# Per-expert loading of W1 in two batches on the SP queue, and an earlier Vector step for the low part of the transposed second layer norm

A Trainium2 kernel in raw Bass, reviewed for correctness before it was run.

## The reference

~~~python
import numpy as np
import jax
import jax.numpy as jnp
def _softmax(x, axis=-1):
    return jax.nn.softmax(x, axis=axis)
def _gelu(x):
    return jax.nn.gelu(x, approximate=True)
def _silu(x):
    return jax.nn.silu(x)
def _sigmoid(x):
    return jax.nn.sigmoid(x)
def _layernorm(x, axis=-1, eps=1e-05):
    m = jnp.mean(x, axis=axis, keepdims=True)
    v = jnp.var(x, axis=axis, keepdims=True)
    return (x - m) / jnp.sqrt(v + eps)
def _scatter_add(tgt, idx, src, axis=0):
    return tgt.at[idx].add(src)
def _segment_sum(src, seg, n):
    return jax.ops.segment_sum(src, seg, n)
kernel_name = 'mk_xattn_ffn_d1_seqx_r8_addac0'
def setup_inputs(seed: int=0):
    np.random.seed(seed)
    _w = jnp.asarray
    def _rec_inputs():
        import jax
        import jax.numpy as jnp
        _rk = jax.random.key(seed)
        x = -0.0002928 + 1 * jax.random.normal(jax.random.fold_in(_rk, 1), (16, 256, 128), jnp.float32)
        _lenS = 256 - jax.random.randint(jax.random.fold_in(_rk, 7), (16,), 0, max(1, 256 // 4) + 1, jnp.int32)
        _lenS2 = 64 - jax.random.randint(jax.random.fold_in(_rk, 8), (16,), 0, max(1, 64 // 4) + 1, jnp.int32)
        _ctx_1024P = jax.random.normal(jax.random.fold_in(_rk, 11), (16, 16, 128), jnp.float32)
        _ctx_1024c = jax.random.dirichlet(jax.random.fold_in(_rk, 511), 0.3 * jnp.ones((16,), jnp.float32), (16, 64))
        _ctx_1024t = jnp.einsum('bsk,bkd->bsd', _ctx_1024c, _ctx_1024P)
        _ctx_1024t = _ctx_1024t * jax.lax.rsqrt(jnp.mean(jnp.square(_ctx_1024t)) + 1e-12) * 0.953939
        ctx_1024 = -1.39393e-06 + 0.999914 * (_ctx_1024t + 0.3 * jax.random.normal(jax.random.fold_in(_rk, 611), (16, 64, 128), jnp.float32))
        return (x, ctx_1024)
    x, ctx_1024 = _rec_inputs()
    def _L0_xattn_setup():
        import jax, jax.numpy as jnp
        import numpy as np
        EMBED_DIM = 128
        NUM_HEADS = 16
        HEAD_DIM = EMBED_DIM // NUM_HEADS
        B, NQ, K = (2, 256, 256)
        key = jax.random.key(seed)
        ks = jax.random.split(key, 11)
        s = 1.0 / np.sqrt(EMBED_DIM)
        return {'Q_input': jax.random.normal(ks[0], (B, NQ, EMBED_DIM), jnp.float32), 'K_input': jax.random.normal(ks[1], (B, K, EMBED_DIM), jnp.float32), 'V_input': jax.random.normal(ks[2], (B, K, EMBED_DIM), jnp.float32), 'Wq': jax.random.normal(ks[3], (EMBED_DIM, EMBED_DIM), jnp.float32) * s, 'bq': jnp.zeros((EMBED_DIM,), jnp.float32), 'Wk': jax.random.normal(ks[4], (EMBED_DIM, EMBED_DIM), jnp.float32) * s, 'bk': jnp.zeros((EMBED_DIM,), jnp.float32), 'Wv': jax.random.normal(ks[5], (EMBED_DIM, EMBED_DIM), jnp.float32) * s, 'bv': jnp.zeros((EMBED_DIM,), jnp.float32), 'Wo': jax.random.normal(ks[6], (EMBED_DIM, EMBED_DIM), jnp.float32) * s, 'bo': jnp.zeros((EMBED_DIM,), jnp.float32)}
    _L0_xattn_all = _L0_xattn_setup()
    _L0_xattn_in = {k: v for k, v in _L0_xattn_all.items() if k in ('Wq', 'bq', 'Wk', 'bk', 'Wv', 'bv', 'Wo', 'bo')}
    del _L0_xattn_all
    def _L0_ffn_setup():
        import jax, jax.numpy as jnp
        import numpy as np
        D_MODEL = 128
        D_FF = 512
        NUM_EXPERTS = 8
        B, N = (16, 128)
        key = jax.random.key(seed)
        ks = jax.random.split(key, 7)
        s_in = 1.0 / np.sqrt(D_MODEL)
        s_ff = 1.0 / np.sqrt(D_FF)
        return {'x': jax.random.normal(ks[0], (B, N, D_MODEL), dtype=jnp.float32), 'Wr': jax.random.uniform(ks[1], (D_MODEL, NUM_EXPERTS), jnp.float32, -s_in, s_in), 'br': jax.random.uniform(ks[2], (NUM_EXPERTS,), jnp.float32, -s_in, s_in), 'W1': jax.random.uniform(ks[3], (NUM_EXPERTS, D_MODEL, D_FF), jnp.float32, -s_in, s_in), 'b1': jax.random.uniform(ks[4], (NUM_EXPERTS, D_FF), jnp.float32, -s_in, s_in), 'W2': jax.random.uniform(ks[5], (NUM_EXPERTS, D_FF, D_MODEL), jnp.float32, -s_ff, s_ff), 'b2': jax.random.uniform(ks[6], (NUM_EXPERTS, D_MODEL), jnp.float32, -s_ff, s_ff)}
    _L0_ffn_all = _L0_ffn_setup()
    _L0_ffn_in = {k: v for k, v in _L0_ffn_all.items() if k in ('Wr', 'br', 'W1', 'b1', 'W2', 'b2')}
    del _L0_ffn_all
    return {'x': x, 'ctx_1024': ctx_1024, 'L0_xattn_Wq': _L0_xattn_in['Wq'], 'L0_xattn_bq': _L0_xattn_in['bq'], 'L0_xattn_Wk': _L0_xattn_in['Wk'], 'L0_xattn_bk': _L0_xattn_in['bk'], 'L0_xattn_Wv': _L0_xattn_in['Wv'], 'L0_xattn_bv': _L0_xattn_in['bv'], 'L0_xattn_Wo': _L0_xattn_in['Wo'], 'L0_xattn_bo': _L0_xattn_in['bo'], 'L0_ffn_Wr': _L0_ffn_in['Wr'], 'L0_ffn_br': _L0_ffn_in['br'], 'L0_ffn_W1': _L0_ffn_in['W1'], 'L0_ffn_b1': _L0_ffn_in['b1'], 'L0_ffn_W2': _L0_ffn_in['W2'], 'L0_ffn_b2': _L0_ffn_in['b2']}
def reference(x, ctx_1024, L0_xattn_Wq, L0_xattn_bq, L0_xattn_Wk, L0_xattn_bk, L0_xattn_Wv, L0_xattn_bv, L0_xattn_Wo, L0_xattn_bo, L0_ffn_Wr, L0_ffn_br, L0_ffn_W1, L0_ffn_b1, L0_ffn_W2, L0_ffn_b2):
    import jax
    import jax.numpy as jnp
    def _L0_xattn_ref(Q_input, K_input, V_input, Wq, bq, Wk, bk, Wv, bv, Wo, bo):
        import jax, jax.numpy as jnp
        import numpy as np
        EMBED_DIM = 128
        NUM_HEADS = 16
        HEAD_DIM = EMBED_DIM // NUM_HEADS
        B, NQ, K = (2, 256, 256)
        b, n_q, _ = Q_input.shape
        k = K_input.shape[1]
        Q = Q_input @ Wq.T + bq
        Kp = K_input @ Wk.T + bk
        V = V_input @ Wv.T + bv
        Q = Q.reshape(b, n_q, NUM_HEADS, HEAD_DIM).transpose(0, 2, 1, 3)
        Kp = Kp.reshape(b, k, NUM_HEADS, HEAD_DIM).transpose(0, 2, 1, 3)
        V = V.reshape(b, k, NUM_HEADS, HEAD_DIM).transpose(0, 2, 1, 3)
        scores = jnp.einsum('bhqd,bhkd->bhqk', Q, Kp) / jnp.sqrt(jnp.float32(HEAD_DIM))
        weights = jax.nn.softmax(scores, axis=-1)
        attn = jnp.einsum('bhqk,bhkd->bhqd', weights, V)
        attn = attn.transpose(0, 2, 1, 3).reshape(b, n_q, EMBED_DIM)
        return attn @ Wo.T + bo
    def _L0_ffn_ref(x, Wr, br, W1, b1, W2, b2):
        import jax, jax.numpy as jnp
        import numpy as np
        D_MODEL = 128
        D_FF = 512
        NUM_EXPERTS = 8
        B, N = (16, 128)
        scores = jnp.einsum('bh,he->be', x.mean(axis=1), Wr) + br
        top1 = jnp.argmax(scores, axis=-1)
        w1 = W1[top1]
        c1 = b1[top1]
        w2 = W2[top1]
        c2 = b2[top1]
        h = jax.nn.relu(jnp.einsum('bnh,bhf->bnf', x, w1) + c1[:, None, :])
        out = jnp.einsum('bnf,bfh->bnh', h, w2) + c2[:, None, :]
        return out
    x = x + _L0_xattn_ref(_layernorm(x, axis=-1), ctx_1024, ctx_1024, L0_xattn_Wq, L0_xattn_bq, L0_xattn_Wk, L0_xattn_bk, L0_xattn_Wv, L0_xattn_bv, L0_xattn_Wo, L0_xattn_bo)
    x = x + _L0_ffn_ref(_layernorm(x, axis=-1), L0_ffn_Wr, L0_ffn_br, L0_ffn_W1, L0_ffn_b1, L0_ffn_W2, L0_ffn_b2)
    return x
_drawn_inputs = setup_inputs
def setup_inputs(seed=0):
    import zlib
    import numpy as np
    out = dict(_drawn_inputs(seed))
    spreads = {'L0_xattn_bq': (0.0, 0.1),
     'L0_xattn_bk': (0.0, 0.8),
     'L0_xattn_bv': (0.0, 0.1),
     'L0_xattn_bo': (0.0, 0.1)}
    factors = {'L0_ffn_b1': 3.152}
    for name, (base, spread) in spreads.items():
        noise = np.random.default_rng([zlib.crc32(name.encode()), seed]).standard_normal(out[name].shape)
        drawn = base * np.exp(spread * noise) if base else spread * noise
        out[name] = jnp.asarray(drawn.astype(out[name].dtype))
    for name, factor in factors.items():
        out[name] = (out[name] * factor).astype(out[name].dtype)
    return out
~~~

## The kernel before

This version passed the check below.

Parts that the change does not touch are left out, as marked.

~~~python
import numpy as np
import concourse.bass as bass
from concourse import mybir
from contextlib import ExitStack
F32 = mybir.dt.float32
F32R = mybir.dt.float32r
U32 = mybir.dt.uint32
ALU = mybir.AluOpType
ACT = mybir.ActivationFunctionType
AX_X = mybir.AxisListType.X
P = 128
HEADS = 16
HG = 4
GROUPS = HEADS // HG
PARTS = 3
EPS = 1e-5
_WIDTHS = [("ident", P), ("wq_t", P), ("wk_t", P), ("wr", 8), ("bq_col", 1), ("bk_col", 1), ("k_mask", HG),
           ("v_mask", 64), ("head_sel", HEADS), ("wv_t", P), ("wo_t", P), ("bv_row", P), ("bo_row", P), ("br_row", 8)]
COL = {}
_at = 0
for _name, _w in _WIDTHS:
    COL[_name] = (_at, _at + _w)
    _at += _w
CONST_W = _at
FIRST_W = COL["wv_t"][0]
def xattn_moe_kernel(nc, x, ctx_t, consts, experts, out):
    B, TOK, D = x.shape
    KEYS = ctx_t.shape[2] // 2
    QT = TOK // P
    HD = D // HEADS
    FC = 4
    F = FC * P
    NE = experts.shape[0]
    GR = HG * HD
    SR = PARTS * GR
    MR = SR + HEADS
    GK = HG * KEYS
    PAIRS = HEADS // 2
    SCALE = 1.0 / float(np.sqrt(np.float32(HD)))
    assert D == P and QT == 2 and 2 * KEYS == P and SR == 96
    with ExitStack() as ctx:
        def sb(name, shape, dt=F32):
            return ctx.enter_context(nc.sbuf_tensor(name, shape, dt))
        def psum(name, shape):
            return ctx.enter_context(nc.psum_tensor(name, shape, F32))
        def sem(name):
            return ctx.enter_context(nc.semaphore(name))
# ... lines 48 to 81 left out
        xn2 = sb("xn2", [P, 2, QT, D])
        xn2_t = sb("xn2_t", [P, 2, 2, TOK], F32R)
        w1_all = sb("w1_all", [P, NE, 2, F], F32R)
        w1_parts = sb("w1_parts", [P, 2, 2, F], F32R)
        tok_sum = sb("tok_sum", [P, 2])
        route = sb("route", [1, NE])
        route_top = sb("route_top", [1, 8])
        expert_id = sb("expert_id", [1, 2, 8], U32)
        EW = FC + F + D
# ... lines 91 to 95 left out
        ps_q = psum("ps_q", [P, 2, TOK])
        ps_o = psum("ps_o", [P, 2, TOK])
        ps_ring = [psum(f"ps_ring{k}", [P, 2, TOK]) for k in range(3)]
        def const(name):
# ... lines 100 to 107 left out
        XLOADS = [0, 1, 4, 10, B]
        FIRST_B = B // 4
        POOL_EXPERTS = NE - 3
        KPIECES = [(0, FIRST_B, ps_max[0]), (FIRST_B, 3 * FIRST_B, ps_max[1]), (3 * FIRST_B, B,
                                                              ps_ring[0].rearrange("p a t -> p (a t)"))]
        V_BANKS = [ps_o, ps_pv, ps_ring[1], ps_ring[2]]
        x_in = [sem(f"x_in{k}") for k in range(len(XLOADS) - 1)]
        cst_in = [sem(f"cst_in{k}") for k in range(2)]
        ctx_in = [sem(f"ctx_in{k}") for k in range(2)]
        w1_in = sem("w1_in")
        kstack_in = [sem(f"kstack_in{k}") for k in range(2)]
        qstack_in = [sem(f"qstack_in{k}") for k in range(2)]
        max_in = [sem(f"max_in{k}") for k in range(2)]
# ... lines 121 to 136 left out
        xn2_done = sem("xn2_done")
        xn2t_low = sem("xn2t_low")
        route_done = sem("route_done")
        top_done = sem("top_done")
# ... lines 141 to 150 left out
        exp_done = sem("exp_done")
        xn2t_done = sem("xn2t_done")
        w1_high = sem("w1_high")
        k_proj = sem("k_proj")
# ... lines 155 to 159 left out
        s_done = sem("s_done")
        sum_done = sem("sum_done")
        pv_done = sem("pv_done")
        o_proj = sem("o_proj")
        tr2_done = sem("tr2_done")
        logit_done = sem("logit_done")
        up_done = sem("up_done")
        down_done = sem("down_done")
        half_set = sem("half_set")
        ve1_done = sem("ve1_done")
        nm1_done = sem("nm1_done")
        rstd1_done = sem("rstd1_done")
        shift1_done = sem("shift1_done")
        vdiag_done = sem("vdiag_done")
        xbo_done = sem("xbo_done")
        kdiag_done = sem("kdiag_done")
        x1b2_done = sem("x1b2_done")
        ve2_done = sem("ve2_done")
        rstd2_done = sem("rstd2_done")
        w1_low = sem("w1_low")
        LAST = B + 4
        def hold(engine, i):
            if not isinstance(i, int):
                engine.sem_inc(passed[engine is nc.vector], 1)
        def pipeline(engine, step, after_step=None):
            def peeled(t):
                step(0, t, lambda k: 0 <= t + k < B, lambda k: t + k)
                if after_step and t in after_step:
                    after_step[t]()
            for t in range(-3, 5):
                peeled(t)
            with engine.Fori(2, B // 2 - 2) as i:
                for j in (1, 2):
                    step(i, j, lambda k: True, lambda k: 4)
            for t in range(B - 3, LAST):
                peeled(t)
        block = ctx.enter_context(nc.Block())
        @block.sync
        def _(sp):
            def load_x(k):
                a, b = XLOADS[k], XLOADS[k + 1]
                sp.dma_start(x_sb[:, a:b], x[a:b].rearrange("b (p q) d -> p b q d", q=QT)).then_inc(x_in[k], 16)
            load_x(0)
            sp.dma_start(ctx_sb[:, 0:FIRST_B], ctx_t[0:FIRST_B].rearrange("b p k -> p b k")).then_inc(ctx_in[0], 16)
            load_x(1)
            load_x(2)
            load_x(3)
            sp.dma_start(w1_all[:, :, 1, :].bitcast(F32), experts[:, :, 0:F].rearrange("e p c -> p e c")).then_inc(w1_in, 16)
            def stack_k(b0, b1, pieces, landed):
                cols = slice(b0 * KEYS, b1 * KEYS)
                sp.wait_ge(khi_done, pieces)
                sp.wait_ge(khi_copied, 2 * pieces)
                for g in range(GROUPS):
                    sp.dma_start(k_stack[:, g, cols], k_parts[GR * g:GR * (g + 1), :, cols].bitcast(F32)
                                 ).then_inc(landed, 16)
            def step(i, j, has, age):
                if has(1):
                    n, u, par = 2 * i + j + 1, i + (j + 1) // 2, (j + 1) % 2
                    sp.wait_ge(q_done, n + 1)
                    sp.wait_ge(qhi_copied, n + 1)
                    hold(sp, i)
                    if age(1) >= 2:
                        sp.wait_ge(s_done, GROUPS * (n - 1))
                    for g in range(GROUPS):
                        sp.dma_start(q_stack[0:SR, par, g, :].bitcast(F32),
                                     q_parts[GR * g:GR * (g + 1), par].bitcast(F32)).then_inc(qstack_in[par], 16)
                if has(-4):
                    n, par = 2 * i + j - 4, (j - 4) % 2
                    sp.wait_ge(y_done, n + 1)
                    sp.dma_start(out[bass.ds(n, 1)].rearrange("b (p q) d -> p (b q d)", q=QT),
                                 y_sb[:, par].rearrange("p q d -> p (q d)")).then_inc(y_out[par], 16)
                if has(0):
                    n, par = 2 * i + j, j % 2
                    sp.wait_ge(maxt_done, n + 1)
                    sp.dma_start(q_stack[SR:MR, par].bitcast(F32),
                                 negmax_t[:, par, :].bitcast(F32).unsqueeze(1).to_broadcast([HEADS, GROUPS, TOK])
                                 ).then_inc(max_in[par], 16)
                if has(-2):
                    n, par = 2 * i + j - 2, (j - 2) % 2
                    if age(-2) == 0:
                        sp.wait_ge(w1_low, POOL_EXPERTS)
                        sp.wait_ge(w1_low_too, NE - POOL_EXPERTS)
                    sp.wait_ge(id_done, n + 1)
                    hold(sp, i)
                    if age(-2) >= 2:
                        sp.wait_ge(down_done, n - 1)
                        sp.wait_ge(x1b2_done, n - 1)
                        hold(sp, i)
                    e = sp.value_load(expert_id[0:1, par, 0:1], min_val=0, max_val=NE - 1)
                    sp.dma_start(w1_parts[:, par].rearrange("p a c -> p (a c)").bitcast(F32),
                                 w1_all[:, bass.ds(e, 1)].rearrange("p o a c -> p (o a c)").bitcast(F32)
                                 ).then_inc(up_in[par], 16)
                    sp.dma_start(ew[:, par], experts[bass.ds(e, 1), :, F:].rearrange("o p c -> p (o c)")
                                 ).then_inc(down_in[par], 16)
            pipeline(sp, step, {-2: lambda: stack_k(0, FIRST_B, 1, kstack_in[0]),
                                0: lambda: stack_k(FIRST_B, B, len(KPIECES), kstack_in[1])})
            for par in range(2):
                sp.wait_ge(y_out[par], 16 * (B // 2))
        @block.gpsimd
        def _(pool):
            nc.gpsimd.memset(minus_half[:], -0.5).then_inc(half_set, 1)
            nc.gpsimd.memset(eps_sb[:], EPS).then_inc(half_set, 1)
            nc.gpsimd.memset(minus_one[:], -1.0).then_inc(half_set, 1)
            def rsqrt(n, par, mv, ve, rstd, st_done, ve_done, rstd_done):
                pool.wait_ge(st_done, n + 1)
                nc.gpsimd.tensor_tensor(ve[:, par], mv[:, par, :, 1:2], eps_sb[:].unsqueeze(2), ALU.add
                                        ).then_inc(ve_done, 1)
                pool.wait_ge(ve_done, n + 1)
                nc.gpsimd.tensor_tensor(rstd[:, par], ve[:, par], minus_half[:].unsqueeze(2), ALU.pow
                                        ).then_inc(rstd_done, 1)
            def diag_k(i, j, age):
                n, par = 2 * i + j, j % 2
                if age == 0:
                    pool.wait_ge(kstack_in[0], 16 * GROUPS)
                if age >= 2:
                    pool.wait_ge(s_done, GROUPS * (n - 1))
                for g in range(GROUPS):
                    nc.gpsimd.tensor_tensor(
                        k_diag[0:SR, par, g * GK:(g + 1) * GK].rearrange("r (h k) -> r h k", h=HG),
                        k_stack[:, g, bass.ds(n * KEYS, KEYS)].unsqueeze(1).to_broadcast([SR, HG, KEYS]),
                        const("k_mask")[0:SR].unsqueeze(2).to_broadcast([SR, HG, KEYS]), ALU.mult
                    ).then_inc(kdiag_done, 1)
            def step(i, j, has, age):
                if has(-1):
                    n, par = 2 * i + j - 1, (j - 1) % 2
                    if age(-1) >= 2:
                        pool.wait_ge(x1_done, n - 1)
                    nc.gpsimd.tensor_tensor(x_bo[:, par], x_sb[:, bass.ds(n, 1)].rearrange("p o q d -> p (o q) d"),
                                            const("bo_row").unsqueeze(1).to_broadcast([P, QT, D]), ALU.add
                                            ).then_inc(xbo_done, 1)
                if has(-2):
                    rsqrt(2 * i + j - 2, (j - 2) % 2, mv2, ve2, rstd2, st2_done, ve2_done, rstd2_done)
                if has(1) and age(1) == 1:
                    diag_k(i, j + 1, 1)
                if has(2):
                    n, par = 2 * i + j + 2, j % 2
                    if age(2) >= 2:
                        pool.wait_ge(xn1_done, QT * (n - 1))
                    rsqrt(n, par, mv1, ve1, rstd1, st1_done, ve1_done, rstd1_done)
                    nc.gpsimd.tensor_tensor(nm1[:, par], mv1[:, par, :, 0:1], minus_one[:].unsqueeze(2), ALU.mult
                                            ).then_inc(nm1_done, 1)
                    pool.wait_ge(rstd1_done, n + 1)
                    pool.wait_ge(nm1_done, n + 1)
# ... lines 303 to 306 left out
                    pool.wait_ge(v_ready, 4)
                    if age(-1) >= 2:
                        pool.wait_ge(pv_done, n - 1)
                    nc.gpsimd.tensor_tensor(
                        v_diag[:, par].rearrange("p (a t) c -> p a t c", a=2),
                        v_sb[:, bass.ds(n, 1), :].rearrange("p o (t c) -> p o t c", c=32).to_broadcast([P, 2, 4, 32]),
                        const("v_mask").rearrange("p (a c) -> p a c", a=2).unsqueeze(2).to_broadcast([P, 2, 4, 32]),
                        ALU.mult).then_inc(vdiag_done, 1)
                if has(-3):
                    n, u, par = 2 * i + j - 3, i + (j - 3) // 2, (j - 3) % 2
                    pool.wait_ge(down_in[par], 16 * (u + 1))
                    if age(-3) >= 1:
                        pool.wait_ge(y_done, n)
                    nc.gpsimd.tensor_tensor(x1_b2[:], x1[:, par],
                                            b2_of(par).unsqueeze(1).to_broadcast([P, QT, D]), ALU.add
                                            ).then_inc(x1b2_done, 1)
                if has(1) and age(1) != 1:
                    diag_k(i, j + 1, age(1))
            def constants_loaded():
                pool.wait_ge(cst_in[0], 16)
                pool.wait_ge(cst_in[1], 16)
            def low_w1(first, last):
                for e in range(first, last):
                    pool.wait_ge(w1_high, e + 1)
                    nc.gpsimd.tensor_tensor(w1_all[:, e, 1, :], w1_all[:, e, 1, :].bitcast(F32),
                                            w1_all[:, e, 0, :].bitcast(F32), ALU.subtract).then_inc(w1_low, 1)
            def after_two():
                low_w1(4, POOL_EXPERTS)
                pool.wait_ge(kstack_in[1], 16 * GROUPS)
            pool.wait_ge(half_set, 3)
            pipeline(pool, step, {-2: constants_loaded,
                                  0: lambda: low_w1(0, 2), 1: lambda: low_w1(2, 4), 2: after_two})
        @block.scalar
        def _(act):
            act.dma_start(cst[:, 0:FIRST_W], consts[:, 0:FIRST_W]).then_inc(cst_in[0], 16)
            act.dma_start(cst[:, FIRST_W:], consts[:, FIRST_W:]).then_inc(cst_in[1], 16)
            act.dma_start(ctx_sb[:, FIRST_B:], ctx_t[FIRST_B:].rearrange("b p k -> p b k")).then_inc(ctx_in[1], 16)
            act.wait_ge(half_set, 1)
            nc.scalar.activation(table_in[:], minus_half[:], ACT.Exp)
            def high_k(pieces):
                for c in pieces:
                    a, b, bank = KPIECES[c]
                    act.wait_ge(k_proj, c + 1)
                    nc.scalar.activation(k_parts[:, 0, a * KEYS:b * KEYS],
                                         bank[:, 0:(b - a) * KEYS], ACT.Identity,
                                         bias=const("bk_col")).then_inc(khi_done, 1)
            def high_w1(first, last):
                act.wait_ge(w1_in, 16)
                for e in range(first, last):
                    nc.scalar.copy(w1_all[:, e, 0, :], w1_all[:, e, 1, :].bitcast(F32)).then_inc(w1_high, 1)
            def exp_group(i, j, g):
                n = 2 * i + j
                act.wait_ge(s_done, GROUPS * n + g + 1)
                nc.scalar.activation(probs_t[:, 2 * g:2 * g + 2, :], ps_ring[(2 + g) % 3][:], ACT.Exp,
                                     scale=SCALE).then_inc(exp_done, 1)
            def relu(i, j, half):
                n, par = 2 * i + j, j % 2
                for c in (2 * half, 2 * half + 1):
                    act.wait_ge(up_done, 2 * n + half + 1)
                    nc.scalar.activation(hid_t[:, c, :], ps_ring[half][:, c % 2, :], ACT.Relu,
                                         bias=b1_of(par, c)).then_inc(hid_done, 1)
            def step(i, j, has, age):
                if has(-1):
                    if age(-1) >= 1:
                        act.wait_ge(pv_done, 2 * i + j - 1)
                    exp_group(i, j - 1, 0)
                if has(1):
                    n, u, par = 2 * i + j + 1, i + (j + 1) // 2, (j + 1) % 2
                    act.wait_ge(q_proj, n + 1)
                    if age(1) >= 2:
                        act.wait_ge(qstack_in[par], 16 * GROUPS * u)
                    nc.scalar.activation(q_parts[:, par, 0, :], ps_q[:, 1, :], ACT.Identity,
                                         bias=const("bq_col")).then_inc(qhi_done, 1)
                    act.wait_ge(qhi_done, n + 1)
                    nc.scalar.copy(q_parts[:, par, 2, :], q_parts[:, par, 0, :].bitcast(F32)).then_inc(qhi_copied, 1)
                if has(-1):
                    for g in range(1, GROUPS):
                        exp_group(i, j - 1, g)
                if has(-2):
                    n, par = 2 * i + j - 2, (j - 2) % 2
                    act.wait_ge(tr2_done, n + 1)
                    if age(-2) >= 2:
                        act.wait_ge(up_done, 2 * (n - 1))
                        act.wait_ge(logit_done, n - 1)
                    nc.scalar.activation(xn2_t[:, par, 0, :], ps_o[:, 1, :], ACT.Identity,
                                         accum_out=tok_sum[:, par:par + 1]).then_inc(xn2t_done, 1)
                if has(2):
                    n, par = 2 * i + j + 2, j % 2
                    act.wait_ge(shift1_done, n + 1)
                    if age(2) >= 2:
                        act.wait_ge(tr1_done, n - 1)
                    for q in range(QT):
                        nc.scalar.activation(xn1[:, par, q, :],
                                             x_sb[:, bass.ds(n, 1), q, :].rearrange("p o d -> p (o d)"),
                                             ACT.Identity, scale=rstd1[:, par, q, :], bias=shift1[:, par, q, :]
                                             ).then_inc(xn1_done, 1)
                if has(0):
                    n, u, par = 2 * i + j, i + j // 2, j % 2
                    act.wait_ge(tmax_done, n + 1)
                    if age(0) >= 2:
                        act.wait_ge(max_in[par], 16 * u)
                    nc.scalar.copy(negmax_t[:, par, :], ps_max[1][0:HEADS, 0:TOK]).then_inc(maxt_done, 1)
                if has(1) and age(1) == 0:
                    high_k([1, 2])
                if has(2):
                    n = 2 * i + j + 2
                    act.wait_ge(tr1_done, n + 1)
                    if age(2) >= 1:
                        act.wait_ge(q_proj, n)
                    nc.scalar.copy(xn1_t[:], ps_q[:, 0, :]).then_inc(xn1t_done, 1)
                if has(-3):
                    act.wait_ge(down_in[(j - 3) % 2], 16 * (i + (j - 3) // 2 + 1))
                    if age(-3) >= 1:
                        act.wait_ge(down_done, 2 * i + j - 3)
                    relu(i, j - 3, 0)
                    relu(i, j - 3, 1)
            pipeline(act, step, {-2: lambda: high_k([0]), 0: lambda: high_w1(0, NE // 2),
                                 1: lambda: high_w1(NE // 2, NE)})
        @block.tensor
        def _(pe):
            ident = const("ident")
            pe.wait_ge(cst_in[0], 16)
            def project_k(pieces):
                for c in pieces:
                    a, b, bank = KPIECES[c]
                    pe.wait_ge(ctx_in[min(c, 1)], 16)
                    nc.tensor.matmul(bank[:, 0:(b - a) * KEYS], const("wk_t"), ctx_sb[:, a:b, 0:KEYS],
# ... lines 434 to 479 left out
            def up(i, j, half, exp_before):
# ... lines 481 to 483 left out
                for c in (2 * half, 2 * half + 1):
                    for w_part, x_part in ((0, 0), (0, 1), (1, 0)):
                        mm = nc.tensor.matmul(ps_ring[half][:, c % 2, :], w1_parts[:, par, w_part, c * P:(c + 1) * P],
                                              xn2_t[:, par, x_part, :], start=(w_part + x_part == 0),
                                              stop=(w_part == 1))
                mm.then_inc(up_done, 1)
            def down(i, j, half):
                n, par = 2 * i + j, j % 2
# ... lines 492 to 499 left out
            def heads_product(i, j, bank, part, weights, done):
# ... lines 501 to 508 left out
                mm.then_inc(done, 1)
            def step(i, j, has, age):
                if has(0):
                    n, u, par = 2 * i + j, i + j // 2, j % 2
                    pe.wait_ge(qstack_in[par], 16 * GROUPS * (u + 1))
                    pe.wait_ge(kdiag_done, GROUPS * (n + 1))
                    if age(0) == 0:
                        pe.wait_ge(khi_copied, 2 * len(KPIECES))
                    scores_for_max(i, j, 0, age(0))
                if has(-1):
# ... lines 519 to 545 left out
                if has(-2):
                    n, par = 2 * i + j - 2, (j - 2) % 2
                    pe.wait_ge(xn2_done, QT * (n + 1))
                    if age(-2) >= 1:
                        pe.wait_ge(xn2t_low, n)
                    for q in range(QT):
                        mm = nc.tensor.transpose(ps_o[:, 1, q * P:(q + 1) * P], xn2[:, par, q, :], ident)
                    mm.then_inc(tr2_done, 1)
                if has(-1):
# ... lines 555 to 559 left out
                    heads_product(i, j - 1, ps_q, 0,
                                  lambda a, c: cst[:, COL["v_mask"][0] + 32 * a:COL["v_mask"][0] + 32 * (a + 1)],
                                  sum_done)
                if has(-2):
                    n, par = 2 * i + j - 2, (j - 2) % 2
                    pe.wait_ge(xn2t_done, n + 1)
                    nc.tensor.matmul(ps_o[0:1, 0, 0:NE], tok_sum[:, par:par + 1], const("wr"),
                                     start=True, stop=True).then_inc(logit_done, 1)
                if has(0):
# ... lines 569 to 575 left out
                if has(-1):
# ... lines 577 to 581 left out
                    pe.wait_ge(vdiag_done, n + 1)
                    heads_product(i, j - 1, ps_pv, 1, lambda a, c: v_diag[:, par, c, :], pv_done)
                if has(-3):
                    n, u, par = 2 * i + j - 3, i + (j - 3) // 2, (j - 3) % 2
                    pe.wait_ge(up_in[par], 16 * (u + 1))
                    pe.wait_ge(xn2t_low, n + 1)
                    up(i, j - 3, 0, has(-1))
                if has(2):
# ... lines 590 to 600 left out
                if has(-1):
# ... lines 602 to 605 left out
                    for q in range(QT):
                        mm = nc.tensor.matmul(ps_o[:, 0, q * P:(q + 1) * P], attn_t[:, q * P:(q + 1) * P],
                                              const("wo_t"), start=True, stop=True)
                    mm.then_inc(o_proj, 1)
            pipeline(pe, step, {-2: lambda: project_k([0]), 0: banks_emptied})
        @block.vector
        def _(dve):
            dve.wait_ge(x_in[0], 16)
            def low_k(pieces):
                for c in pieces:
                    b0, b1, bank = KPIECES[c]
                    cols = slice(b0 * KEYS, b1 * KEYS)
                    dve.wait_ge(khi_done, c + 1)
                    nc.vector.scalar_tensor_tensor(
                        out=k_parts[:, 2, cols], in0=bank[:, 0:(b1 - b0) * KEYS], scalar=const("bk_col"),
                        in1=k_parts[:, 0, cols].bitcast(F32), op0=ALU.add, op1=ALU.subtract).then_inc(khi_copied, 1)
                    nc.vector.tensor_copy(k_parts[:, 1, cols], k_parts[:, 0, cols].bitcast(F32)
                                          ).then_inc(khi_copied, 1)
            def first_k():
# ... lines 625 to 627 left out
            def rest():
                a, b = COL["head_sel"]
                for par in range(2):
                    nc.vector.tensor_copy(
                        k_diag[SR:MR, par, :].rearrange("r (h k) -> r h k", h=HEADS),
                        cst[SR:MR, a:b].unsqueeze(2).to_broadcast([HEADS, HEADS, KEYS])).then_inc(sel_done, 1)
                low_k([1, 2])
                v_of([0])
            def v_of(quarters):
                for c in quarters:
                    dve.wait_ge(v_proj, c + 1)
                    nc.vector.tensor_tensor(v_sb[:, 4 * c:4 * (c + 1), :],
                                            V_BANKS[c].rearrange("p a (b d) -> p (a b) d", d=D),
                                            const("bv_row").unsqueeze(1).to_broadcast([P, 4, D]), ALU.add
                                            ).then_inc(v_ready, 1)
            def low_w1():
                dve.wait_ge(w1_high, NE)
                for e in range(POOL_EXPERTS, NE):
                    nc.vector.tensor_tensor(w1_all[:, e, 1, :], w1_all[:, e, 1, :].bitcast(F32),
                                            w1_all[:, e, 0, :].bitcast(F32), ALU.subtract).then_inc(w1_low_too, 1)
            def later():
                v_of([1, 2, 3])
                dve.wait_ge(x_in[2], 16)
            def reduce_max(i, j, q, half):
                n, par = 2 * i + j, j % 2
                dve.wait_ge(smax_done, 4 * n + 2 * q + half + 1)
                nc.vector.tensor_reduce(negmax[:, par, q, half * 8:(half + 1) * 8],
                                        ps_max[half][:].rearrange("p (h k) -> p h k", k=KEYS),
                                        AX_X, ALU.max, negate=True).then_inc(max_done, 1)
            def step(i, j, has, age):
                if has(0):
                    if age(0) >= 2:
                        dve.wait_ge(tmax_done, 2 * i + j - 1)
                    if has(-2):
                        dve.wait_ge(st2_raw, 2 * i + j - 1)
                    reduce_max(i, j, 0, 0)
                elif has(-2):
                    dve.wait_ge(st2_raw, 2 * i + j - 1)
                if has(-2):
                    par = (j - 2) % 2
                    for q in range(QT):
                        st = nc.vector.bn_aggr(mv2[:, par, q, :], stats2[:, par, q, :])
                    st.then_inc(st2_done, 1)
                if has(0):
                    reduce_max(i, j, 0, 1)
                if has(1):
                    n, u, par = 2 * i + j + 1, i + (j + 1) // 2, (j + 1) % 2
                    dve.wait_ge(qhi_done, n + 1)
                    if age(1) >= 2:
                        dve.wait_ge(qstack_in[par], 16 * GROUPS * u)
                    nc.vector.scalar_tensor_tensor(
                        out=q_parts[:, par, 1, :], in0=ps_q[:, 1, :], scalar=const("bq_col"),
                        in1=q_parts[:, par, 0, :].bitcast(F32), op0=ALU.add, op1=ALU.subtract
                    ).then_inc(q_done, 1)
                if has(-3):
                    n, par = 2 * i + j - 3, (j - 3) % 2
                    dve.wait_ge(xn2t_done, n + 1)
                    if age(-3) >= 2:
                        dve.wait_ge(up_done, 2 * (n - 1))
                    nc.vector.tensor_tensor(xn2_t[:, par, 1, :], ps_o[:, 1, :], xn2_t[:, par, 0, :].bitcast(F32),
                                            ALU.subtract).then_inc(xn2t_low, 1)
                if has(-2):
                    n, par = 2 * i + j - 2, (j - 2) % 2
                    dve.wait_ge(rstd2_done, n + 1)
                    if age(-2) >= 2:
                        dve.wait_ge(tr2_done, n - 1)
                    for q in range(QT):
                        nc.vector.tensor_scalar(xn2[:, par, q, :], x1[:, par, q, :], mv2[:, par, q, 0:1],
                                                rstd2[:, par, q, :], ALU.subtract, ALU.mult).then_inc(xn2_done, 1)
                if has(0):
                    reduce_max(i, j, 1, 0)
                    reduce_max(i, j, 1, 1)
                if has(-4):
                    n, par = 2 * i + j - 4, (j - 4) % 2
                    dve.wait_ge(down_done, n + 1)
                    dve.wait_ge(x1b2_done, n + 1)
                    if age(-4) >= 1:
                        dve.wait_ge(y_out[1 - par], 16 * (i + (j - 5) // 2 + 1))
                    nc.vector.tensor_tensor(y_sb[:, par], ps_pv[:, 0, :].rearrange("p (q d) -> p q d", q=QT),
                                            x1_b2[:], ALU.add).then_inc(y_done, 1)
                if has(-1):
                    n = 2 * i + j - 1
                    dve.wait_ge(sum_done, n + 1)
                    if age(-1) >= 1:
                        dve.wait_ge(attn_done, n)
                    nc.vector.reciprocal(inv_sum[:], ps_q[:, 0, :]).then_inc(inv_done, 1)
                if has(-2):
                    n, u, par = 2 * i + j - 2, i + (j - 2) // 2, (j - 2) % 2
                    dve.wait_ge(logit_done, n + 1)
                    if age(-2) >= 1:
                        dve.wait_ge(id_done, n)
                    if age(-2) >= 2:
                        dve.wait_ge(up_in[par], 16 * u)
                    nc.vector.scalar_tensor_tensor(out=route[:], in0=ps_o[0:1, 0, 0:NE], scalar=1.0 / TOK,
                                                   in1=const("br_row")[0:1], op0=ALU.mult, op1=ALU.add
                                                   ).then_inc(route_done, 1)
                if has(-1):
                    n = 2 * i + j - 1
                    dve.wait_ge(inv_done, n + 1)
                    dve.wait_ge(pv_done, n + 1)
                    if age(-1) >= 1:
                        dve.wait_ge(o_proj, n)
                    nc.vector.tensor_tensor(attn_t[:], ps_pv[:, 1, :], inv_sum[:], ALU.mult).then_inc(attn_done, 1)
                if has(3):
                    n, par = 2 * i + j + 3, (j + 3) % 2
                    if has(-2):
                        dve.wait_ge(route_done, n - 4)
                    for q in range(QT):
                        st = nc.vector.bn_stats(stats1[:, par, q, :],
                                                x_sb[:, bass.ds(n, 1), q, :].rearrange("p o d -> p (o d)"))
                    st.then_inc(st1_raw, 1)
                elif has(-2):
                    dve.wait_ge(route_done, 2 * i + j - 1)
                if has(-2):
                    nc.vector.max(route_top[:], route[:]).then_inc(top_done, 1)
                if has(-2):
                    dve.wait_ge(top_done, 2 * i + j - 1)
                if has(3):
                    dve.wait_ge(st1_raw, 2 * i + j + 4)
                    if age(3) >= 2:
                        dve.wait_ge(shift1_done, 2 * i + j + 2)
                if has(-1):
                    n, par = 2 * i + j - 1, (j - 1) % 2
                    dve.wait_ge(o_proj, n + 1)
                    dve.wait_ge(xbo_done, n + 1)
                    if age(-1) >= 2:
                        dve.wait_ge(x1b2_done, n - 1)
                    nc.vector.tensor_tensor(x1[:, par], ps_o[:, 0, :].rearrange("p (q d) -> p q d", q=QT),
                                            x_bo[:, par], ALU.add).then_inc(x1_done, 1)
                if has(-2):
                    nc.vector.max_index(expert_id[:, (j - 2) % 2, :], route_top[:], route[:]).then_inc(id_done, 1)
                if has(3):
                    par = (j + 3) % 2
                    for q in range(QT):
                        st = nc.vector.bn_aggr(mv1[:, par, q, :], stats1[:, par, q, :])
                    st.then_inc(st1_done, 1)
                if has(-1):
                    n, par = 2 * i + j - 1, (j - 1) % 2
                    dve.wait_ge(x1_done, n + 1)
                    for q in range(QT):
                        st = nc.vector.bn_stats(stats2[:, par, q, :], x1[:, par, q, :])
                    st.then_inc(st2_raw, 1)
            pipeline(dve, step, {-3: lambda: dve.wait_ge(x_in[1], 16), -2: first_k, -1: rest, 0: later, 2: low_w1,
                                 4: lambda: dve.wait_ge(x_in[3], 16)})
_ARGS = ["x", "ctx_t", "consts", "experts"]
def kernel(**inputs):
# ... lines 774 to 777 left out
    B, TOK, D = x.shape
    KEYS = ctx.shape[1]
    W1, W2 = a["L0_ffn_W1"], a["L0_ffn_W2"]
    NE, _, F = W1.shape
    HD = D // HEADS
# ... lines 783 to 801 left out
    consts = np.concatenate([parts[name] for name in COL], axis=1)
    experts = np.concatenate([
        W1,
        a["L0_ffn_b1"].reshape(NE, F // P, P).transpose(0, 2, 1),
        W2.reshape(NE, F // P, P, D).transpose(0, 2, 1, 3).reshape(NE, P, F // P * D),
        np.broadcast_to(a["L0_ffn_b2"][:, None, :], (NE, P, D)),
    ], axis=2)
    arrays = {"x": x, "ctx_t": np.concatenate([ctx, ctx], axis=1).transpose(0, 2, 1), "consts": consts, "experts": experts}
    nc = _bacc.Bacc("TRN2", target_bir_lowering=False, num_devices=1)
    in_map, args = {}, []
    for name in _ARGS:
        v = np.ascontiguousarray(arrays[name])
        in_map[f"in_{name}"] = v
        args.append(nc.dram_tensor(f"in_{name}", v.shape, mybir.dt.from_np(v.dtype), kind="ExternalInput").ap())
    args.append(nc.dram_tensor("out_y", x.shape, F32, kind="ExternalOutput").ap())
# ... lines 817 to 820 left out
~~~

## The change

The single large W1 load is replaced by eight per-expert loads. Four are issued after SP's step -1 and four after its step 0, so the K and Q stacking transfers are not queued behind 2 MiB of weights, and ScalarE can start splitting the first four experts once they are in. On VectorE, the subtraction that makes the low part of `xn2_t` moves from the step after the transpose into the same step, just after the routing logits. PE then finds `xn2t_low` already satisfied when it starts the up projection.

~~~diff
--- before.py
+++ after.py
@@ -203,9 +203,11 @@
             sp.dma_start(ctx_sb[:, 0:FIRST_B], ctx_t[0:FIRST_B].rearrange("b p k -> p b k")).then_inc(ctx_in[0], 16)
             load_x(1)
             load_x(2)
             load_x(3)
-            sp.dma_start(w1_all[:, :, 1, :].bitcast(F32), experts[:, :, 0:F].rearrange("e p c -> p e c")).then_inc(w1_in, 16)
+            def load_w1(first, last):
+                for e in range(first, last):
+                    sp.dma_start(w1_all[:, e, 1, :].bitcast(F32), experts[e, :, 0:F]).then_inc(w1_in, 16)
             def stack_k(b0, b1, pieces, landed):
                 cols = slice(b0 * KEYS, b1 * KEYS)
                 sp.wait_ge(khi_done, pieces)
                 sp.wait_ge(khi_copied, 2 * pieces)
@@ -250,10 +252,13 @@
                                  w1_all[:, bass.ds(e, 1)].rearrange("p o a c -> p (o a c)").bitcast(F32)
                                  ).then_inc(up_in[par], 16)
                     sp.dma_start(ew[:, par], experts[bass.ds(e, 1), :, F:].rearrange("o p c -> p (o c)")
                                  ).then_inc(down_in[par], 16)
-            pipeline(sp, step, {-2: lambda: stack_k(0, FIRST_B, 1, kstack_in[0]),
-                                0: lambda: stack_k(FIRST_B, B, len(KPIECES), kstack_in[1])})
+            def after_zero():
+                stack_k(FIRST_B, B, len(KPIECES), kstack_in[1])
+                load_w1(NE // 2, NE)
+            pipeline(sp, step, {-2: lambda: stack_k(0, FIRST_B, 1, kstack_in[0]), -1: lambda: load_w1(0, NE // 2),
+                                0: after_zero})
             for par in range(2):
                 sp.wait_ge(y_out[par], 16 * (B // 2))
         @block.gpsimd
         def _(pool):
@@ -350,9 +355,9 @@
                     nc.scalar.activation(k_parts[:, 0, a * KEYS:b * KEYS],
                                          bank[:, 0:(b - a) * KEYS], ACT.Identity,
                                          bias=const("bk_col")).then_inc(khi_done, 1)
             def high_w1(first, last):
-                act.wait_ge(w1_in, 16)
+                act.wait_ge(w1_in, 16 * last)
                 for e in range(first, last):
                     nc.scalar.copy(w1_all[:, e, 0, :], w1_all[:, e, 1, :].bitcast(F32)).then_inc(w1_high, 1)
             def exp_group(i, j, g):
                 n = 2 * i + j
@@ -678,15 +683,8 @@
                     nc.vector.scalar_tensor_tensor(
                         out=q_parts[:, par, 1, :], in0=ps_q[:, 1, :], scalar=const("bq_col"),
                         in1=q_parts[:, par, 0, :].bitcast(F32), op0=ALU.add, op1=ALU.subtract
                     ).then_inc(q_done, 1)
-                if has(-3):
-                    n, par = 2 * i + j - 3, (j - 3) % 2
-                    dve.wait_ge(xn2t_done, n + 1)
-                    if age(-3) >= 2:
-                        dve.wait_ge(up_done, 2 * (n - 1))
-                    nc.vector.tensor_tensor(xn2_t[:, par, 1, :], ps_o[:, 1, :], xn2_t[:, par, 0, :].bitcast(F32),
-                                            ALU.subtract).then_inc(xn2t_low, 1)
                 if has(-2):
                     n, par = 2 * i + j - 2, (j - 2) % 2
                     dve.wait_ge(rstd2_done, n + 1)
                     if age(-2) >= 2:
@@ -720,8 +718,15 @@
                         dve.wait_ge(up_in[par], 16 * u)
                     nc.vector.scalar_tensor_tensor(out=route[:], in0=ps_o[0:1, 0, 0:NE], scalar=1.0 / TOK,
                                                    in1=const("br_row")[0:1], op0=ALU.mult, op1=ALU.add
                                                    ).then_inc(route_done, 1)
+                if has(-2):
+                    n, par = 2 * i + j - 2, (j - 2) % 2
+                    dve.wait_ge(xn2t_done, n + 1)
+                    if age(-2) >= 2:
+                        dve.wait_ge(up_done, 2 * (n - 1))
+                    nc.vector.tensor_tensor(xn2_t[:, par, 1, :], ps_o[:, 1, :], xn2_t[:, par, 0, :].bitcast(F32),
+                                            ALU.subtract).then_inc(xn2t_low, 1)
                 if has(-1):
                     n = 2 * i + j - 1
                     dve.wait_ge(inv_done, n + 1)
                     dve.wait_ge(pv_done, n + 1)
~~~

## The check

The check is the build for the chip, then a run in the instruction-level simulator with its race detector on. The run must end, and the outputs must be finite and agree with the reference within bounds. The ways it can end:

A. it passes
B. a data race: two accesses to the same memory (SBUF, PSUM or DRAM) that nothing orders, a PSUM bank conflict among them
C. a semaphore race: a wait that different increments can meet, or an increment or clear that is not ordered with a wait and can change what the wait sees
D. deadlock or hang: instructions wait on each other for ever, whether the build finds the cycle, the simulator stops, or the run times out
E. NaN or inf turns up in an output or on the way
F. wrong values: finite, but they differ from the reference by more than the check allows
G. a read of memory that was never written or still holds another tile's data, or an access out of bounds
H. the build refuses the kernel: no space, an operand or instruction that the hardware rules do not allow, or a check of the builder such as low-precision accumulation
I. the chip stops the program with an error

## The review, before the run

**W1 loads and `w1_in` (least trusted).** Before the change one DMA raised `w1_in` by 16 and ACT waited for 16. Now eight DMAs on the SP queue each add 16. ACT waits twice through `act.wait_ge(w1_in, 16 * last)`: for 64 after its step 0 and for 128 after its step 1. The wait for 128 is the full total, so only all eight loads can meet it.

The wait for 64 is sound only if loads 4..7 cannot add anything until it has passed or loads 0..3 have landed. SP issues them in `after_zero`, so the question is what holds SP there:
- SP step 0 waits for `q_done` and `qhi_copied` to reach 2, and `maxt_done` to reach 1. ACT supplies its share of these inside its own step 0.
- `stack_k(FIRST_B, B, 3, ...)` waits for `khi_done` 3 and `khi_copied` 6. `high_k([1, 2])` runs where `age(1) == 0`, in ACT's step -1, and DVE's copies run in `rest` after step -1.
- `high_w1(0, 4)` comes after ACT's step 0, so every one of these signals precedes ACT's wait. Nothing makes SP wait for that wait, or for loads 0..3 to land.

Loads 0..3 and 4..7 can therefore be in flight together on one semaphore. The Trainium skill's DMA page says each of up to 16 engines posts its own +1, that completion is not FIFO per issuing engine, and that two in-flight DMAs sharing a semaphore can meet a wait early. For example, loads 0..2 give 48, load 3 gives 15, and one engine of load 4 gives 1. That makes 64 while 8 partitions of expert 3 have not landed. `nc.scalar.copy(w1_all[:, e, 0, :], ...)` would then read them.

Elsewhere the code never takes such a partial wait on DMAs. `x_in`, `cst_in`, `ctx_in` and `kstack_in` have one semaphore per batch, and `qstack_in`, `up_in`, `max_in` and `y_out` are split by parity. A detector that follows ordering should report the wait for 64 even if the simulated timing is benign. The doubt left is whether it treats increments from one queue as ordered.

**W1 shapes and users.** `experts[e, :, 0:F]` is [128, 512] and matches `w1_all[:, e, 1, :]`. Pool and DVE low parts wait on `w1_high`, and the `w1_parts` copy waits for `w1_low` 5 and `w1_low_too` 3. These counts are unchanged.

**Deadlock.** SP reaches `load_w1(4, 8)` using signals from step 0 or earlier. ACT needs 128 only after step 1. There is no cycle.

**Moved subtraction, `ps_o`.** At step t it now handles n = t-2. It follows `route`, which waits for `logit_done` n+1, so the transpose, ACT's read and the logit matmul are finished. The logit matmul's `start=True` clears written bits, not the data in `ps_o[:, 1]`. PE's next write to this bank is o_proj, whose input is `attn_t`. DVE produces that after the subtraction, and the code already relies on in-order completion within an engine (`st.then_inc` on the last of two). The wait lines before o_proj are not shown, but it must wait for `attn_done`.

The next transpose waits for `xn2t_low` >= n and also for `xn2_done`. The latter follows DVE's x1 read of `ps_o[:, 0]` in the preceding step, so the earlier `xn2t_low` does not open a bank conflict.

**Moved subtraction, `xn2_t`.** Overwriting parity n needs up(n-2) finished. `up_done >= 2*(n-1)` says so, and ACT already waited for the same value before `xn2t_done`, so no new stall arises. ACT's later overwrite of part 0 comes behind a transpose that waits for `xn2t_low`.

**Counts and parity.** `has(-2)` covers n = 0..B-1 across peeled steps and the loop, giving B increments. PE's waits for n and n+1 are met one step earlier than before. `(j - 2) % 2` gives the right parity in the loop.

**Numerics and space.** The arithmetic and the allocations are unchanged.

Chances: A 19%, B 7%, C 66%, D 3%, E 1%, F 2%, G 1%, H 1%, I 0%.

Forecast: C.

## The result

The version failed with a semaphore race.

~~~text
SemaphoreRace: SP (I-87) increments semaphore 108:w1_in from 64 to 80 and is not ordered after Activation (I-904)'s wait for it >= 64, which can be met by SP (I-69) (incremented it to 16), SP (I-70) (incremented it to 32), SP (I-71) (incremented it to 48), SP (I-72) (incremented it to 64) and also by SP (I-70) (incremented it to 32), SP (I-71) (incremented it to 48), SP (I-72) (incremented it to 64) and this update: on hardware the wait may pass after either.
~~~

## The repair

A later version passed the same check. Against the failing version:

~~~diff
--- before.py
+++ after.py
@@ -108,19 +108,19 @@
         XLOADS = [0, 1, 4, 10, B]
         FIRST_B = B // 4
         POOL_EXPERTS = NE - 3
         KPIECES = [(0, FIRST_B, ps_max[0]), (FIRST_B, 3 * FIRST_B, ps_max[1]), (3 * FIRST_B, B,
                                                               ps_ring[0].rearrange("p a t -> p (a t)"))]
         V_BANKS = [ps_o, ps_pv, ps_ring[1], ps_ring[2]]
         x_in = [sem(f"x_in{k}") for k in range(len(XLOADS) - 1)]
         cst_in = [sem(f"cst_in{k}") for k in range(2)]
         ctx_in = [sem(f"ctx_in{k}") for k in range(2)]
-        w1_in = sem("w1_in")
+        w1_in = [sem(f"w1_in{k}") for k in range(2)]
         kstack_in = [sem(f"kstack_in{k}") for k in range(2)]
         qstack_in = [sem(f"qstack_in{k}") for k in range(2)]
         max_in = [sem(f"max_in{k}") for k in range(2)]
         up_in = [sem(f"up_in{k}") for k in range(2)]
         down_in = [sem(f"down_in{k}") for k in range(2)]
         y_out = [sem(f"y_out{k}") for k in range(2)]
         passed = [sem("sp_passed"), sem("dve_passed")]
         sel_done = sem("sel_done")
         khi_copied = sem("khi_copied")
@@ -200,19 +200,19 @@
                 a, b = XLOADS[k], XLOADS[k + 1]
                 sp.dma_start(x_sb[:, a:b], x[a:b].rearrange("b (p q) d -> p b q d", q=QT)).then_inc(x_in[k], 16)
             load_x(0)
             sp.dma_start(ctx_sb[:, 0:FIRST_B], ctx_t[0:FIRST_B].rearrange("b p k -> p b k")).then_inc(ctx_in[0], 16)
             load_x(1)
             load_x(2)
             load_x(3)
             def load_w1(first, last):
                 for e in range(first, last):
-                    sp.dma_start(w1_all[:, e, 1, :].bitcast(F32), experts[e, :, 0:F]).then_inc(w1_in, 16)
+                    sp.dma_start(w1_all[:, e, 1, :].bitcast(F32), experts[e, :, 0:F]).then_inc(w1_in[2 * e // NE], 16)
             def stack_k(b0, b1, pieces, landed):
                 cols = slice(b0 * KEYS, b1 * KEYS)
                 sp.wait_ge(khi_done, pieces)
                 sp.wait_ge(khi_copied, 2 * pieces)
                 for g in range(GROUPS):
                     sp.dma_start(k_stack[:, g, cols], k_parts[GR * g:GR * (g + 1), :, cols].bitcast(F32)
                                  ).then_inc(landed, 16)
             def step(i, j, has, age):
                 if has(1):
@@ -350,19 +350,19 @@
             nc.scalar.activation(table_in[:], minus_half[:], ACT.Exp)
             def high_k(pieces):
                 for c in pieces:
                     a, b, bank = KPIECES[c]
                     act.wait_ge(k_proj, c + 1)
                     nc.scalar.activation(k_parts[:, 0, a * KEYS:b * KEYS],
                                          bank[:, 0:(b - a) * KEYS], ACT.Identity,
                                          bias=const("bk_col")).then_inc(khi_done, 1)
             def high_w1(first, last):
-                act.wait_ge(w1_in, 16 * last)
+                act.wait_ge(w1_in[2 * first // NE], 16 * (last - first))
                 for e in range(first, last):
                     nc.scalar.copy(w1_all[:, e, 0, :], w1_all[:, e, 1, :].bitcast(F32)).then_inc(w1_high, 1)
             def exp_group(i, j, g):
                 n = 2 * i + j
                 act.wait_ge(s_done, GROUPS * n + g + 1)
                 nc.scalar.activation(probs_t[:, 2 * g:2 * g + 2, :], ps_ring[(2 + g) % 3][:], ACT.Exp,
                                      scale=SCALE).then_inc(exp_done, 1)
             def relu(i, j, half):
                 n, par = 2 * i + j, j % 2
~~~

## Why

The fault is one semaphore shared by two batches of loads. `load_w1` attaches `.then_inc(w1_in, 16)` to every per-expert DMA. SP runs `load_w1(0, NE // 2)` after its step -1 and `load_w1(NE // 2, NE)` inside `after_zero`. With NE = 8 that makes eight increments of 16 on a single count.

ACT takes the count in two stages through `act.wait_ge(w1_in, 16 * last)`: 64 after its step 0 and 128 after its step 1. The wait for 64 is meant to say that experts 0..3 are in. It says only that 64 has been counted.

Nothing makes SP hold the second batch until that wait has passed. Between the two batches SP waits only for these signals:
- `q_done` and `qhi_copied` at 2, and `maxt_done` at 1, in its step 0;
- `khi_done` at 3 and `khi_copied` at 6, in `stack_k(FIRST_B, B, len(KPIECES), kstack_in[1])`.

ACT's part of these is issued in its step 0 or earlier, and `high_w1(0, NE // 2)` comes only after that step. SP does not wait on `w1_in` or `w1_high` there either, so loads 0..3 may still be in flight when load 4 is issued.

The tool's numbers follow. I-69 to I-72 take the count to 16, 32, 48 and 64, and I-87 takes it from 64 to 80. Only `load_w1` increments the semaphore, so the first four are experts 0..3 and I-87, the fifth, is expert 4. The ordered set gives 4 × 16 = 64. The second set in the message leaves out I-69 and puts I-87 in its place, and is 64 as well. In that case ACT's wait is met without expert 0's increment, and with single engine increments mixed, as in the review's 48 + 15 + 1, `nc.scalar.copy(w1_all[:, e, 0, :], ...)` may read bytes that have not landed. The detector does not take loads on one queue as completing in order.

The wait for 128 is not at fault. It is the whole total, so every load must have finished.

The repair makes three edits, and all are needed. `w1_in` becomes a list of two semaphores. `.then_inc(w1_in[2 * e // NE], 16)` sends experts 0..3 to the first and 4..7 to the second. `act.wait_ge(w1_in[2 * first // NE], 16 * (last - first))` waits for 64 on the matching one. Each semaphore now gets exactly 4 × 16 = 64 in the whole run, so 64 can be met only by all four loads of its batch, in whatever order they finish. This cures the fault and does not merely quiet the check, because the wait again implies that the data it guards has landed.

The repair diff contains nothing else. The earlier `xn2_t` subtraction on VectorE and the placing of the loads around SP's steps are not in it, and the repaired version passed with them in place. Neither had to change to cure this failure.

The message reports a possible early pass. It does not show that any copy read stale data in the simulated run.

## On a chip

It could do harm: ScalarE could copy part of an expert's W1 before it lands, and the split weights could then be wrong. The Trainium skill's page "DMA: Bandwidth & Descriptors" says that increments of two in-flight DMAs sharing a semaphore can fill a wait early, and reports stale reads seen on trn2 from it. How often it would happen here, with `stack_k` between the batches, is shown by nothing above.

## The review in hindsight

The review was right, and it named the place as the least trusted. The deciding step was the question of what holds SP before the second batch: "Nothing makes SP wait for that wait, or for loads 0..3 to land." It listed the actual waits rather than trusting the distance between the batches, and it cleared the wait for 128 as the full total.

Its worked example mixed single engine increments, 48 + 15 + 1. The tool's example is coarser, with the whole of load 4 standing in for the whole of load 0. Both rest on the same missing order. The doubt it left open, whether increments from one queue count as ordered, is settled by the message: they do not.

One sentence is loose: "Elsewhere the code never takes such a partial wait on DMAs." `qstack_in[par]` is a running count that PE waits for at `16 * GROUPS * (u + 1)`, below its final total until the last use of that parity. There the parity split is only half the safety. The other half is that SP waits for `s_done` before it issues the next transfers of that parity. Naming that guard would have shown more exactly what `w1_in` lacked.

## What to carry to other kernels

When one DMA is split into several on one semaphore, look at every wait below the total the semaphore will reach. For each such wait, check what keeps the later increments from being issued before either it has passed or the loads it counts have landed; being on the same queue and later in program order is not enough. Where nothing does, the cure used here is a separate semaphore for each batch, waited for at that batch's full count.
